# Finishing the last tile of the last sum in quarter-width pieces: its matmuls, statistics and semaphore in the layers stage

A Trainium2 kernel in raw Bass, reviewed for correctness before it was run.

## The reference

~~~python
import numpy as np
import jax
import jax.numpy as jnp
def _softmax(x, axis=-1):
    return jax.nn.softmax(x, axis=axis)
def _gelu(x):
    return jax.nn.gelu(x, approximate=True)
def _silu(x):
    return jax.nn.silu(x)
def _sigmoid(x):
    return jax.nn.sigmoid(x)
def _layernorm(x, axis=-1, eps=1e-05):
    m = jnp.mean(x, axis=axis, keepdims=True)
    v = jnp.var(x, axis=axis, keepdims=True)
    return (x - m) / jnp.sqrt(v + eps)
def _scatter_add(tgt, idx, src, axis=0):
    return tgt.at[idx].add(src)
def _segment_sum(src, seg, n):
    return jax.ops.segment_sum(src, seg, n)
kernel_name = 'mk_gnn_resnorm_d4_gnn_r8_872fdf'
def setup_inputs(seed: int=0):
    np.random.seed(seed)
    _w = jnp.asarray
    def _rec_inputs():
        import jax
        import jax.numpy as jnp
        _gk = jax.random.key(seed)
        x = -7.329e-05 + 0.9999 * jax.random.normal(jax.random.fold_in(_gk, 1), (1250, 1024), jnp.float32)
        _s = jax.random.randint(jax.random.fold_in(_gk, 2), (10000,), 0, 1250, jnp.int32)
        _d = jax.random.randint(jax.random.fold_in(_gk, 3), (10000,), 0, 1250, jnp.int32)
        _loop = jnp.arange(1250, dtype=jnp.int32)
        src = jnp.concatenate([_s, _d, _loop])
        dst = jnp.concatenate([_d, _s, _loop])
        _o = jnp.argsort(dst, stable=True)
        src = src[_o]
        dst = dst[_o]
        edge_weight = -0.000130211 + 0.031236 * jax.random.normal(jax.random.fold_in(_gk, 13), (21250,), jnp.float32)
        return (x, src, dst, edge_weight)
    x, src, dst, edge_weight = _rec_inputs()
    def _L0_gnn_setup():
        import jax, jax.numpy as jnp
        import numpy as np
        INDIM = 1024
        OUTDIM = 1024
        NNZ = 8192
        N = 6250
        key = jax.random.key(seed)
        k1, k2, k3, k4, k5 = jax.random.split(key, 5)
        x = jax.random.normal(k1, (N, INDIM), dtype=jnp.float32)
        stdv = np.sqrt(6.0 / (INDIM + OUTDIM))
        nnz_weight = jax.random.uniform(k2, (NNZ,), dtype=jnp.float32, minval=-stdv, maxval=stdv)
        bias = jax.random.normal(k3, (OUTDIM,), dtype=jnp.float32) * 0.02
        row = jax.random.randint(k4, (NNZ,), 0, OUTDIM, dtype=jnp.int64)
        col = jax.random.randint(k5, (NNZ,), 0, INDIM, dtype=jnp.int64)
        edge_index = jnp.stack([row, col])
        return {'x': x, 'nnz_weight': nnz_weight, 'bias': bias, 'edge_index': edge_index}
    _L0_gnn_all = _L0_gnn_setup()
    _L0_gnn_in = {k: v for k, v in _L0_gnn_all.items() if k in ('bias',)}
    del _L0_gnn_all
    def _L1_gnn_setup():
        import jax, jax.numpy as jnp
        import numpy as np
        N = 2500
        E = 40000
        IN = 1024
        HID = 256
        H = 4
        D = HID // H
        OUT = 1024
        EPS = 1e-06
        NEG_SLOPE = 0.2
        key = jax.random.key(seed)
        ks = jax.random.split(key, 8)
        x = jax.random.normal(ks[0], (N, IN), dtype=jnp.float32)
        edge_index = jax.random.randint(ks[1], (2, E), 0, N, dtype=jnp.int64)
        s = 0.02
        return {'x': x, 'edge_index': edge_index, 'rms_w': jnp.ones((IN,), dtype=jnp.float32), 'W_down': jax.random.normal(ks[2], (IN, HID), dtype=jnp.float32) * s, 'Wl': jax.random.normal(ks[3], (HID, HID), dtype=jnp.float32) * s, 'Wr': jax.random.normal(ks[4], (HID, HID), dtype=jnp.float32) * s, 'att': jax.random.normal(ks[5], (H, D), dtype=jnp.float32) * s, 'W_up': jax.random.normal(ks[6], (HID, OUT), dtype=jnp.float32) * s}
    _L1_gnn_all = _L1_gnn_setup()
    _L1_gnn_in = {k: v for k, v in _L1_gnn_all.items() if k in ('rms_w', 'W_down', 'Wl', 'Wr', 'att', 'W_up')}
    del _L1_gnn_all
    def _L2_gnn_setup():
        import jax, jax.numpy as jnp
        import numpy as np
        N_NODES = 1250
        N_EDGES = 20000
        DIM = 1024
        key = jax.random.key(seed)
        k1, k2, k3 = jax.random.split(key, 3)
        x = jax.random.normal(k1, (N_NODES, DIM), dtype=jnp.float32)
        edge_index = jax.random.randint(k2, (2, N_EDGES), 0, N_NODES, dtype=jnp.int64)
        W = jax.random.normal(k3, (DIM, DIM), dtype=jnp.float32) * (1.0 / np.sqrt(DIM))
        b = jnp.zeros((DIM,), dtype=jnp.float32)
        return {'x': x, 'edge_index': edge_index, 'W': W, 'b': b}
    _L2_gnn_all = _L2_gnn_setup()
    _L2_gnn_in = {k: v for k, v in _L2_gnn_all.items() if k in ('W', 'b')}
    del _L2_gnn_all
    def _L3_gnn_setup():
        import jax, jax.numpy as jnp
        import numpy as np
        N_NODES = 3125
        N_EDGES = 50000
        D = 1024
        def _sage_layer(h, edge_src, edge_dst, deg_inv, W_self, W_neigh, b):
            msg = h[edge_src]
            agg = jax.ops.segment_sum(msg, edge_dst, num_segments=h.shape[0])
            mean = agg * deg_inv[:, None]
            return h @ W_self + mean @ W_neigh + b
        key = jax.random.key(seed)
        ks = jax.random.split(key, 8)
        s = 1.0 / np.sqrt(D)
        return {'x': jax.random.normal(ks[0], (N_NODES, D), dtype=jnp.float32), 'edge_src': jax.random.randint(ks[1], (N_EDGES,), 0, N_NODES, dtype=jnp.int32), 'edge_dst': jax.random.randint(ks[2], (N_EDGES,), 0, N_NODES, dtype=jnp.int32), 'W_self0': jax.random.normal(ks[3], (D, D), dtype=jnp.float32) * s, 'W_neigh0': jax.random.normal(ks[4], (D, D), dtype=jnp.float32) * s, 'b0': jnp.zeros((D,), dtype=jnp.float32), 'W_self1': jax.random.normal(ks[5], (D, D), dtype=jnp.float32) * s, 'W_neigh1': jax.random.normal(ks[6], (D, D), dtype=jnp.float32) * s, 'b1': jnp.zeros((D,), dtype=jnp.float32)}
    _L3_gnn_all = _L3_gnn_setup()
    _L3_gnn_in = {k: v for k, v in _L3_gnn_all.items() if k in ('W_self0', 'W_neigh0', 'b0', 'W_self1', 'W_neigh1', 'b1')}
    del _L3_gnn_all
    return {'x': x, 'src': src, 'dst': dst, 'edge_weight': edge_weight, 'L0_gnn_bias': _L0_gnn_in['bias'], 'L1_gnn_rms_w': _L1_gnn_in['rms_w'], 'L1_gnn_W_down': _L1_gnn_in['W_down'], 'L1_gnn_Wl': _L1_gnn_in['Wl'], 'L1_gnn_Wr': _L1_gnn_in['Wr'], 'L1_gnn_att': _L1_gnn_in['att'], 'L1_gnn_W_up': _L1_gnn_in['W_up'], 'L2_gnn_W': _L2_gnn_in['W'], 'L2_gnn_b': _L2_gnn_in['b'], 'L3_gnn_W_self0': _L3_gnn_in['W_self0'], 'L3_gnn_W_neigh0': _L3_gnn_in['W_neigh0'], 'L3_gnn_b0': _L3_gnn_in['b0'], 'L3_gnn_W_self1': _L3_gnn_in['W_self1'], 'L3_gnn_W_neigh1': _L3_gnn_in['W_neigh1'], 'L3_gnn_b1': _L3_gnn_in['b1']}
def reference(x, src, dst, edge_weight, L0_gnn_bias, L1_gnn_rms_w, L1_gnn_W_down, L1_gnn_Wl, L1_gnn_Wr, L1_gnn_att, L1_gnn_W_up, L2_gnn_W, L2_gnn_b, L3_gnn_W_self0, L3_gnn_W_neigh0, L3_gnn_b0, L3_gnn_W_self1, L3_gnn_W_neigh1, L3_gnn_b1):
    import jax
    import jax.numpy as jnp
    def _L0_gnn_ref(x, nnz_weight, bias, edge_index):
        import jax, jax.numpy as jnp
        import numpy as np
        INDIM = 1024
        OUTDIM = 1024
        NNZ = 8192
        N = 6250
        row, col = (edge_index[0], edge_index[1])
        W = jnp.zeros((OUTDIM, INDIM), dtype=nnz_weight.dtype).at[row, col].add(nnz_weight)
        return x @ W.T + bias
    def _L1_gnn_ref(x, edge_index, rms_w, W_down, Wl, Wr, att, W_up):
        import jax, jax.numpy as jnp
        import numpy as np
        N = 2500
        E = 40000
        IN = 1024
        HID = 256
        H = 4
        D = HID // H
        OUT = 1024
        EPS = 1e-06
        NEG_SLOPE = 0.2
        n = x.shape[0]
        ms = jnp.mean(jnp.square(x), axis=-1, keepdims=True)
        x = x * jax.lax.rsqrt(ms + EPS) * rms_w
        x = x @ W_down
        loop = jnp.arange(n, dtype=edge_index.dtype)
        src = jnp.concatenate([edge_index[0], loop])
        dst = jnp.concatenate([edge_index[1], loop])
        xl = (x @ Wl).reshape(n, H, D)
        xr = (x @ Wr).reshape(n, H, D)
        msg = xl[src] + xr[dst]
        act = jnp.where(msg > 0, msg, NEG_SLOPE * msg)
        e = jnp.einsum('ehd,hd->eh', act, att)
        m = jax.ops.segment_max(e, dst, num_segments=n)
        p = jnp.exp(e - m[dst])
        denom = jax.ops.segment_sum(p, dst, num_segments=n)
        alpha = p / (denom[dst] + 1e-16)
        out = jax.ops.segment_sum(alpha[..., None] * xl[src], dst, num_segments=n)
        out = out.reshape(n, HID)
        return out @ W_up
    def _L2_gnn_ref(x, edge_index, W, b):
        import jax, jax.numpy as jnp
        import numpy as np
        N_NODES = 1250
        N_EDGES = 20000
        DIM = 1024
        n = x.shape[0]
        loops = jnp.arange(n, dtype=edge_index.dtype)
        src = jnp.concatenate([edge_index[0], loops])
        dst = jnp.concatenate([edge_index[1], loops])
        deg = jax.ops.segment_sum(jnp.ones_like(dst, dtype=x.dtype), dst, num_segments=n)
        dinv = jnp.where(deg > 0, jax.lax.rsqrt(deg), jnp.zeros_like(deg))
        norm = dinv[src] * dinv[dst]
        h = x @ W
        msg = h[src] * norm[:, None]
        out = jax.ops.segment_sum(msg, dst, num_segments=n) + b
        return jax.nn.relu(out)
    def _L3_gnn_ref(x, edge_src, edge_dst, W_self0, W_neigh0, b0, W_self1, W_neigh1, b1):
        import jax, jax.numpy as jnp
        import numpy as np
        N_NODES = 3125
        N_EDGES = 50000
        D = 1024
        def _sage_layer(h, edge_src, edge_dst, deg_inv, W_self, W_neigh, b):
            msg = h[edge_src]
            agg = jax.ops.segment_sum(msg, edge_dst, num_segments=h.shape[0])
            mean = agg * deg_inv[:, None]
            return h @ W_self + mean @ W_neigh + b
        N = x.shape[0]
        deg = jax.ops.segment_sum(jnp.ones_like(edge_dst, dtype=x.dtype), edge_dst, num_segments=N)
        deg_inv = 1.0 / jnp.maximum(deg, 1.0)
        h = jax.nn.relu(_sage_layer(x, edge_src, edge_dst, deg_inv, W_self0, W_neigh0, b0))
        out = _sage_layer(h, edge_src, edge_dst, deg_inv, W_self1, W_neigh1, b1)
        return out
    edge_index = jnp.stack([src, dst])
    x = _layernorm(x + _L0_gnn_ref(x, edge_weight, L0_gnn_bias, edge_index), axis=-1)
    x = _layernorm(x + _L1_gnn_ref(x, edge_index, L1_gnn_rms_w, L1_gnn_W_down, L1_gnn_Wl, L1_gnn_Wr, L1_gnn_att, L1_gnn_W_up), axis=-1)
    x = _layernorm(x + _L2_gnn_ref(x, edge_index, L2_gnn_W, L2_gnn_b), axis=-1)
    x = _layernorm(x + _L3_gnn_ref(x, src, dst, L3_gnn_W_self0, L3_gnn_W_neigh0, L3_gnn_b0, L3_gnn_W_self1, L3_gnn_W_neigh1, L3_gnn_b1), axis=-1)
    return x
_drawn_inputs = setup_inputs
def setup_inputs(seed=0):
    import zlib
    import numpy as np
    out = dict(_drawn_inputs(seed))
    spreads = {'L1_gnn_rms_w': (1.0, 0.6),
     'L2_gnn_b': (0.0, 0.1),
     'L3_gnn_b0': (0.0, 0.1),
     'L3_gnn_b1': (0.0, 0.1)}
    factors = {'L1_gnn_W_down': 3.25,
     'L1_gnn_Wl': 3.272,
     'L1_gnn_Wr': 8.0,
     'L1_gnn_att': 8.0,
     'L1_gnn_W_up': 3.268}
    for name, (base, spread) in spreads.items():
        noise = np.random.default_rng([zlib.crc32(name.encode()), seed]).standard_normal(out[name].shape)
        drawn = base * np.exp(spread * noise) if base else spread * noise
        out[name] = jnp.asarray(drawn.astype(out[name].dtype))
    for name, factor in factors.items():
        out[name] = (out[name] * factor).astype(out[name].dtype)
    return out
~~~

## The kernel before

This version passed the check below.

Parts that the change does not touch are left out, as marked.

~~~python
from contextlib import ExitStack
import concourse.bass as bass
from concourse import mybir
DT = mybir.dt
F32, F32R, I32 = DT.float32, DT.float32r, DT.int32
ALU = mybir.AluOpType
ACT = mybir.ActivationFunctionType
AX = mybir.AxisListType
P = 128
NODES, EDGES = 1250, 21250
FEAT, HID, HEADS = 1024, 256, 4
HEAD_DIM = HID // HEADS
BLOCKS = -(-NODES // P)
ROWS = BLOCKS * P
KB = FEAT // P
HALF = 512
PART = P // 2
QUAD = HALF // P
PAIR = 2 * P
SUB = 55
SUBS = -(-NODES // SUB)
SUB_TILES = 8
WINDOW = SUB_TILES * P
GROUP = 32
ROW_GROUPS = 6
FINE = 8
ROW_FINES = GROUP // FINE * ROW_GROUPS
ROW_EDGES = GROUP * ROW_GROUPS
ROUNDS = -(-P * ROW_EDGES // WINDOW)
EDGES_HELD = (ROUNDS + 1) * WINDOW + P * ROW_EDGES
CELL = 11
CELL_VIEW = 2 * P
CELL_COLS = CELL * BLOCKS
BATCH = 4
BATCHES = -(-NODES // (CELL * BATCH))
CELLS = BATCH * BATCHES
WEIGHT_BATCHES = -(-FEAT // (CELL * BATCH))
CLEARED_BY_POOL = WEIGHT_BATCHES // 2
CELL_ROUNDS = -(-P * ROW_EDGES // CELL_VIEW)
FIELDS = 3
KH = HID // P
QUADS = SUB_TILES // QUAD
FAR_EDGE = 32768.0
NO_NODE = 4 * ROWS
EPS = 1e-5
RMS_EPS = 1e-6
SLOPE = 0.2
BOUND = 40.0
BIG_ROOT = 2.0 ** 50
LINE = 16
class Memory:
    def __init__(self, nc, ctx, stage):
        self.nc, self.ctx, self.stage, self.named, self.gathered, self.gaps = nc, ctx, stage, [], [], 0
    def sb(self, name, shape, dtype=F32, side=None):
        return self.ctx.enter_context(self.nc.sbuf_tensor(f"{self.stage}_{name}", shape, dtype, side=side))
# ... lines 56 to 58 left out
    def ps(self, name, shape):
        return self.ctx.enter_context(self.nc.psum_tensor(f"{self.stage}_{name}", shape, F32))
    def sem(self, name):
        self.named.append(self.ctx.enter_context(self.nc.semaphore(f"{self.stage}_{name}")))
# ... lines 63 to 210 left out
def build_graph(nc, g, edge_fields, wt_d, w_hi, w_lo, xt_first, xt_d):
    COUNT_LAG = 1
# ... lines 213 to 217 left out
    with nc.Fori(0, rounds), ExitStack() as ctx:
# ... lines 219 to 280 left out
        def _(dve):
# ... lines 282 to 289 left out
            dve.drain()
            nc.vector.tensor_copy(part, fields[:, :, 1]).then_inc(part_made, 1)
            dve.wait_ge(fields_turned, 4)
            for n, held in enumerate((edge_key, edge_src)):
# ... lines 294 to 448 left out
class WeightSplit:
# ... lines 450 to 477 left out
    def wait(self, pe, k):
        pe.wait_ge(self.raw_free, k + 1)
def product(nc, out, hi, lo, split, width=FEAT):
    step = min(width, HALF)
    for k in range(split.blocks):
        split.wait(nc.tensor, k)
        for t, (x, w) in enumerate(((hi, split.hi), (hi, split.lo), (lo, split.hi))):
            for a in range(0, width, step):
# ... lines 486 to 489 left out
class Norm:
# ... lines 491 to 495 left out
    def root(self, act, nc, g, n):
        act.wait_ge(self.var_ready, n)
        nc.scalar.activation(self.rstd[:, :], self.mean_var[:, 1:2], ACT.Sqrt, bias=g["eps"][:, :])\
            .then_inc(self.std_ready, 1)
    def program(self, dve, nc, out, x, n):
        for h in range(2):
            nc.vector.bn_stats(self.stats[:, h, :], x[:, h * HALF:(h + 1) * HALF])
        dve.drain()
        nc.vector.bn_aggr(self.mean_var[:, :], self.stats[:, :, :]).then_inc(self.var_ready, 1)
        dve.wait_ge(self.std_ready, n)
        nc.vector.reciprocal(self.rstd[:, :], self.rstd[:, :])
# ... lines 507 to 509 left out
def front_stage(nc, g, io, w_hi, w_lo, xt_first, x1_d, xl_d, xr_d, loop_d, best, summed, first_src, first_got,
                dst_wide):
    EARLY, CLEAR = BLOCKS - 3, 4
    LAST_ROW, OWN_ROWS = (BLOCKS - 1) * P, 56
    with ExitStack() as ctx:
# ... lines 515 to 595 left out
        def _(sp):
# ... lines 597 to 611 left out
            def store_heads(tile):
# ... lines 613 to 616 left out
                for d, part in zip(xr_d, xr):
                    sp.dma_start(rows(d, tile), part[:, u, :].bitcast(F32)).then_inc(xr_stored[u], 16)
                sp.wait_ge(s["xr_whole"], tile + 1)
                if tile < BLOCKS - 1:
# ... lines 621 to 815 left out
        def _(dve):
# ... lines 817 to 827 left out
            def finish(tile):
# ... lines 829 to 834 left out
                dve.wait_ge(s["multiplied"], tile + 1)
                nc.vector.tensor_tensor(y[:, u, :], y_ps[:, :], x[:, u, :], ALU.add).then_inc(s["y_ps_free"], 1)
                dve.drain()
                norm.program(dve, nc, y[:, u, :], y[:, u, :], tile + 1).then_inc(s["normed"], 1)
            def scale_down(tile):
                u = tile % 2
# ... lines 841 to 977 left out
def attention_stage(nc, g, src_d, dst_d, xl_d, xr_d, best, summed, x1_d, mixed_d, fetched, first_src, first_got,
                    dst_wide):
    UNITS = QUADS * KH
    LAST = SUBS * UNITS
    RAWS = len(fetched.raw)
    FETCH_VISITS, SPLIT_VISITS = (4, 4, 5, 5, 6, 9, 12, 15, 18, 21), (5, 6, 8, 9, 11, 12, 14, 15, 17, 18)
    GOT = 7
    STORE_LAG, AHEAD_VISIT, AHEAD_NEEDS = 5, 17, -(-len(fetched.mixed) * P // SUB)
    rounds = nc.values_load(g["rounds"][0:1, 1:2], min_val=1, max_val=ROUNDS)
    with nc.Fori(0, rounds) as again, ExitStack() as ctx:
# ... lines 988 to 1038 left out
        AHEAD_LOADS = 16 * (len(fetched.x) + len(fetched.mixed))
# ... lines 1040 to 1054 left out
        def _(sp):
            def load(j):
# ... lines 1057 to 1076 left out
                for part in range(2):
                    sp.dma_start(xr[j % 3][part * PART:part * PART + held, :].bitcast(F32),
                                 xr_d[part][j * SUB:j * SUB + held, :]).then_inc(xr_ready[j % 3], 16)
            def fetch(k):
                if k >= RAWS:
# ... lines 1082 to 1149 left out
        def _(pe):
            def messages(i):
# ... lines 1152 to 1161 left out
                for t in range(QUAD):
                    nc.tensor.matmul(message_ps[b][:, t * P:(t + 1) * P], held(j, a)[:, t, k * P:(k + 1) * P],
                                     g["ident"][:, :], is_transpose=True, start=(t == 0), stop=False,
                                     skip_group_check=True)
                if i % UNITS == 0:
                    pe.wait_ge(xr_ready[s], 32 * (j // 3 + 1))
                nc.tensor.matmul(message_ps[b][:, :], xr[s][:, k * P:(k + 1) * P],
                                 hot_t[s][:, a * HALF:(a + 1) * HALF], start=False, stop=True,
                                 skip_group_check=True).then_inc(message_ready, 1)
            def score(i):
                j, a, k = i // UNITS, i % UNITS // KH, i % KH
                pe.wait_ge(bent_ready, i + 1)
                nc.tensor.matmul(row_ps[j % 2][:, :], g["att_rows"][:, k, (1 - a) * HEADS:(1 - a) * HEADS + P],
                                 bent[i % 3][:, :], start=(i % UNITS == 0), stop=(i % UNITS == UNITS - 1),
                                 skip_group_check=True).then_inc(scored, 1)
            def spread(j, u):
                i = j * UNITS + u
# ... lines 1179 to 1182 left out
                nc.tensor.matmul(spread_ps[u % 2][:, :], picked(g, *pair_of(u)), score_rows[:, :],
                                 start=True, stop=True).then_inc(spread_out, 1)
            def take_shift(j):
                pe.wait_ge(shift_ready, j + 1)
                for a in range(QUADS):
                    last = nc.tensor.matmul(row_ps[j % 2][:, :], shift[j % 2][:, (1 - a) * HEADS:(1 - a) * HEADS + P],
                                            hot_t[j % 3][:, a * HALF:(a + 1) * HALF], start=False,
                                            stop=(a == QUADS - 1), skip_group_check=True)
                last.then_inc(shifted, 1)
            def turn(j):
                pe.wait_ge(shifted_out, j + 1)
                for t in range(QUAD):
                    last = nc.tensor.matmul(row_ps[j % 2][:, t * P:(t + 1) * P], shifted_rows[:, t * P:(t + 1) * P],
                                            g["ident"][:, :], is_transpose=True, start=(t == 0),
                                            stop=(t == QUAD - 1), skip_group_check=True)
                last.then_inc(turned, 1)
            def mix(j, tiles):
# ... lines 1200 to 1258 left out
        def _(act):
# ... lines 1260 to 1277 left out
            def keep_sums(j):
                b = j % 2
                by_part = keep[b][:, :].rearrange("p (k t) -> p t k", t=2)
                for part in range(2):
                    last = nc.scalar.activation(by_part[:, part, :], fall[b][part * PART:part * PART + SUB, :], ACT.Exp)
                last.then_inc(keep_ready, 1)
            def take_shifted(j):
# ... lines 1285 to 1291 left out
            def high(n):
                k, columns = n // 2, slice(n % 2 * HALF, (n % 2 + 1) * HALF)
                act.wait_ge(raw_ready[k % RAWS], 16 * (k // RAWS + 1))
                nc.scalar.activation(fetched.hi[k][:, columns], fetched.raw[k % RAWS][:, columns], ACT.Copy)\
                    .then_inc(w_high_ready, 1)
            mark_far(0)
            find_nodes(0)
            for i in range(LAST + 2 * UNITS):
# ... lines 1300 to 1317 left out
                if q == 3 and 1 <= j <= SUBS:
                    take_shifted(j - 1)
            norm.root(act, nc, g, 1)
        @block.vector
        def _(dve):
# ... lines 1323 to 1361 left out
            def weigh(j, half):
                b, tiles = j % 2, slice(half * QUAD, (half + 1) * QUAD)
                if half == 0:
                    dve.wait_ge(exp_ready, j + 1)
# ... lines 1366 to 1391 left out
            def low(n):
                k, columns = n // 2, slice(n % 2 * HALF, (n % 2 + 1) * HALF)
                dve.wait_ge(w_high_ready, n + 1)
                nc.vector.tensor_tensor(fetched.lo[k][:, columns], fetched.raw[k % RAWS][:, columns],
                                        fetched.hi[k][:, columns].bitcast(F32), ALU.subtract).then_inc(w_low_ready, 1)
            def finish_ahead():
                dve.wait_ge(ahead_loaded, AHEAD_LOADS)
# ... lines 1399 to 1403 left out
                for a in range(2):
                    nc.vector.bn_stats(norm.stats[:, a, :], first_x[:, a * HALF:(a + 1) * HALF])
                dve.drain()
                nc.vector.bn_aggr(norm.mean_var[:, :], norm.stats[:, :, :]).then_inc(norm.var_ready, 1)
            def normalise_ahead():
                dve.wait_ge(norm.std_ready, 1)
                nc.vector.reciprocal(norm.rstd[:, :], norm.rstd[:, :])
                dve.drain()
                nc.vector.tensor_scalar(first_x[:, :], first_x[:, :], norm.mean_var[:, 0:1], norm.rstd[:, :],
                                        ALU.subtract, ALU.mult)
                dve.drain()
# ... lines 1415 to 1452 left out
class Fetched:
    def __init__(self, m, io):
# ... lines 1455 to 1461 left out
        self.rows = [rows(io["L1_gnn_W_up"], k) for k in range(KH)] + [rows(io["L2_gnn_W"], k) for k in range(KB)]
        self.hi = [t[:, :] for t in self.up_hi + self.w_hi]
        self.lo = [t[:, :] for t in self.up_lo + self.w_lo]
GCN, GCN_SUM, SELF, NEIGH, HIDDEN_SUM, SELF_NEXT, NEIGH_NEXT, LAST_SUM = range(8)
def layers_stage(nc, g, io, mixed_d, x1_d, x2_d, x3_d, self_d, hidden_d, out_d, fetched):
    DENSE, SUMS, TURNED = (GCN, SELF, NEIGH, SELF_NEXT, NEIGH_NEXT), (GCN_SUM, HIDDEN_SUM, LAST_SUM), (SELF, SELF_NEXT)
    PHASES, LAST = 8, BLOCKS - 1
    MIXED_SLOTS, UP_SLOTS, UP_AHEAD, MIXED_AHEAD = len(fetched.mixed), 3, 2, 3
    SPLIT, RAWS = len(fetched.w_hi), len(fetched.raw)
    WEIGHTS = {SELF: io["L3_gnn_W_self0"], NEIGH: io["L3_gnn_W_neigh0"], SELF_NEXT: io["L3_gnn_W_self1"],
               NEIGH_NEXT: io["L3_gnn_W_neigh1"]}
    STORED = {GCN: x2_d, GCN_SUM: x3_d, SELF: self_d, HIDDEN_SUM: hidden_d, SELF_NEXT: self_d, LAST_SUM: out_d}
    NORMED = (GCN, GCN_SUM, LAST_SUM)
    BIASES = {GCN_SUM: io["L2_gnn_b"], SELF: io["L3_gnn_b0"], SELF_NEXT: io["L3_gnn_b1"]}
    EVEN, ODD = range(0, BLOCKS, 2), range(1, BLOCKS, 2)
    SIDE_LOADS = ([(GCN_SUM, 0), (SELF, 0)] + [(HIDDEN_SUM, t) for t in EVEN] + [(SELF_NEXT, 0)]
                  + [(LAST_SUM, t) for t in EVEN])
    REST_LOADS = ([(GCN_SUM, t) for t in range(BLOCKS)] + [(HIDDEN_SUM, t) for t in ODD]
                  + [(SELF_NEXT, t) for t in range(BLOCKS)] + [(LAST_SUM, t) for t in ODD])
    def unit(phase, t):
        return phase * BLOCKS + t
    def output(phase, t):
        return list(STORED).index(phase) * BLOCKS + t
    def turn_number(phase, t):
        return (0 if phase == GCN else 1 + TURNED.index(phase)) * BLOCKS + t
    def sum_number(phase, t):
        return SUMS.index(phase) * BLOCKS + t
    def raw_number(phase, k):
        return KB - SPLIT + list(WEIGHTS).index(phase) * KB + k if phase in WEIGHTS else k - SPLIT
    with ExitStack() as ctx:
        m = Memory(nc, ctx, "layers")
        parts_hi = m.sb("parts_hi", [P, BLOCKS - KH, FEAT], F32R)
        parts_lo = m.sb("parts_lo", [P, BLOCKS - KH, FEAT], F32R)
        hi = [parts_hi[:, t, :] for t in range(BLOCKS - KH)] + [t[:, :] for t in fetched.up_hi]
        lo = [parts_lo[:, t, :] for t in range(BLOCKS - KH)] + [t[:, :] for t in fetched.up_lo]
        w_hi = [t[:, :] for t in fetched.w_hi + [m.sb(f"w_hi{k}", [P, FEAT], F32R) for k in range(SPLIT, KB)]]
        w_lo = [t[:, :] for t in fetched.w_lo + [m.sb(f"w_lo{k}", [P, FEAT], F32R) for k in range(SPLIT, KB)]]
        raw = [t[:, :] for t in fetched.raw]
        x, mixed = fetched.x, fetched.mixed
        y = [m.sb(f"y{s}", [P, FEAT]) for s in range(2)]
        side = m.sb("side", [P, FEAT])
        rest = m.sb("rest", [P, FEAT])
        counts = [m.sb(f"counts{s}", [P, BLOCKS, P], F32R) for s in range(2)]
        mixed_hi = [m.sb(f"mixed_hi{s}", [P, KH, P], F32R) for s in range(2)]
        mixed_lo = [m.sb(f"mixed_lo{s}", [P, KH, P], F32R) for s in range(2)]
        norm = Norm(m)
        up_ps = m.ps("up_ps", [P, FEAT])
        turn_ps = m.ps("turn_ps", [P, KB * P])
        y_ps = [m.ps(f"y_ps{s}", [P, FEAT]) for s in range(2)]
        x_ready, counts_ready = m.sems("x_ready"), m.sems("counts_ready")
        mixed_ready, up_ready = m.sems("mixed_ready", MIXED_SLOTS), m.sems("up_ready", UP_SLOTS)
        raw_ready, y_stored = m.sems("raw_ready", RAWS), m.sems("y_stored")
        m.gathered = raw_ready + y_stored
        side_ready, side_free, rest_ready, rest_free, loop_added, half_summed, half_normed = (
            m.sem(n) for n in "side_ready side_free rest_ready rest_free loop_added half_summed half_normed".split())
        w_high_ready, w_low_ready, w_free, parts_free = (
            m.sem(n) for n in "w_high_ready w_low_ready w_free parts_free".split())
        mixed_turned, mixed_high, mixed_low, up_multiplied, up_free = (
            m.sem(n) for n in "mixed_turned mixed_high mixed_low up_multiplied up_free".split())
        turned, turned_high, turned_low, multiplied, dense_high, y_ps_free, y_ready = (
            m.sem(n) for n in "turned turned_high turned_low multiplied dense_high y_ps_free y_ready".split())
        def up_tile(t):
            return (x[0], x[1], rest)[t % UP_SLOTS][:, :]
        def mixed_turn(t):
            if t < MIXED_AHEAD:
                return y_ps[1][:, t % 2 * HALF:t % 2 * HALF + KH * P]
            return turn_ps[:, t % 2 * HALF:t % 2 * HALF + KH * P]
        def normed_up(t):
            return (x[0] if t == 0 else y[t % 2])[:, :]
        def stored(engine, phase, t):
            o = output(phase, t)
            engine.wait_ge(y_stored[o % 2], 16 * (o // 2 + 1))
        block = m.block(gpsimd_works=True)
        @block.sync
        def _(sp):
            def load_mixed(t):
                sp.wait_ge(mixed_turned, t - MIXED_SLOTS + 1)
                sp.dma_start(mixed[t % MIXED_SLOTS][:, :], rows(mixed_d, t)).then_inc(mixed_ready[t % MIXED_SLOTS], 16)
            def load_up(t):
                if t >= UP_SLOTS:
                    sp.wait_ge(up_free, t - UP_SLOTS + 1)
                if t == UP_SLOTS:
                    stored(sp, GCN, 0)
                    sp.wait_ge(turned, 1)
                sp.dma_start(up_tile(t), rows(x1_d, t)).then_inc(up_ready[t % UP_SLOTS], 16)
            def load_counts(phase, t):
                c = sum_number(phase, t)
                if c >= 2:
                    before = c - 2
                    sp.wait_ge(multiplied, unit(SUMS[before // BLOCKS], before % BLOCKS) + 1)
                sp.dma_start(counts[c % 2][:, :, :].rearrange("p b n -> p (b n)").bitcast(F32),
                             rows(g["counts_d"], t)).then_inc(counts_ready[c % 2], 16)
            def load_x(phase, t):
# ... lines 1555 to 1562 left out
            def load_bias(phase):
                before = SIDE_LOADS.index((phase, 0))
                if before:
                    sp.wait_ge(side_free, before)
                sp.dma_start(side[:, :], BIASES[phase].partition_broadcast(P)).then_inc(side_ready, 16)
            def load_rest(phase, t):
                before = REST_LOADS.index((phase, t))
                if before:
                    sp.wait_ge(rest_free, before)
                else:
                    sp.wait_ge(up_free, BLOCKS)
                source = GCN if phase == GCN_SUM else GCN_SUM
                stored(sp, source, t)
                sp.dma_start(rest[:, :], rows(STORED[source], t)).then_inc(rest_ready, 16)
            def load_self(phase, t):
                stored(sp, SELF if phase == HIDDEN_SUM else SELF_NEXT, t)
                if t % 2:
                    sp.wait_ge(rest_free, REST_LOADS.index((phase, t)))
                    sp.dma_start(rest[:, :], rows(self_d, t)).then_inc(rest_ready, 16)
                else:
                    sp.wait_ge(side_free, SIDE_LOADS.index((phase, t)))
                    sp.dma_start(side[:, :], rows(self_d, t)).then_inc(side_ready, 16)
            load_up(UP_SLOTS - 1)
            load_bias(GCN_SUM)
# ... lines 1587 to 1618 left out
        def _(pool):
# ... lines 1620 to 1649 left out
            for h in range(2):
                pool.wait_ge(half_normed, h + 1)
                pool.dma_start(rows(out_d, LAST)[:, h * HALF:(h + 1) * HALF], y[o % 2][:, h * HALF:(h + 1) * HALF])\
                    .then_inc(y_stored[o % 2], 16)
# ... lines 1654 to 1656 left out
        def _(pe):
# ... lines 1658 to 1695 left out
            def multiply(phase, t, blocks):
# ... lines 1697 to 1702 left out
                for k in blocks:
                    if t == 0 and (phase != GCN or k >= SPLIT):
                        pe.wait_ge(w_low_ready, raw_number(phase, k) + 1)
                    for p, (rows_in, w) in enumerate(((hi, w_hi), (hi, w_lo), (lo, w_hi))):
                        for a in (0, HALF):
                            last = nc.tensor.matmul(y_ps[n % 2][:, a:a + HALF], rows_in[t][:, k * P:(k + 1) * P],
                                                    w[k][:, a:a + HALF], start=(k == 0 and p == 0),
                                                    stop=(k == KB - 1 and p == 2))
                    if phase in TURNED and t == LAST and k < KB - 1:
                        last.then_inc(w_free, 1)
                if blocks[-1] == KB - 1:
                    last.then_inc(multiplied, 1)
            def add_up(phase, t, tiles):
                n, c = unit(phase, t), sum_number(phase, t)
                if tiles[0] == 0:
                    if phase == GCN_SUM:
                        pe.wait_ge(loop_added, t + 1)
                    else:
                        pe.wait_ge(counts_ready[c % 2], 16 * (c // 2 + 1))
                    pe.wait_ge(y_ps_free, n - 1)
                for k in tiles:
                    if t == 0 and k == LAST:
                        pe.wait_ge(y_ps_free, n)
                    for part in (hi, lo):
                        for a in (0, HALF):
                            last = nc.tensor.matmul(y_ps[n % 2][:, a:a + HALF], counts[c % 2][:, k, :],
                                                    part[k][:, a:a + HALF], start=(k == 0 and part is hi),
                                                    stop=(k == LAST and part is lo))
                    if t == LAST and k == 0:
                        last.then_inc(parts_free, 1)
                if tiles[-1] == LAST:
                    last.then_inc(multiplied, 1)
            def add_up_last():
                n, c = unit(LAST_SUM, LAST), sum_number(LAST_SUM, LAST)
                pe.wait_ge(counts_ready[c % 2], 16 * (c // 2 + 1))
                pe.wait_ge(y_ps_free, n - 1)
                for a in (0, HALF):
                    for k in range(BLOCKS):
                        for part in (hi, lo):
                            last = nc.tensor.matmul(y_ps[n % 2][:, a:a + HALF], counts[c % 2][:, k, :],
                                                    part[k][:, a:a + HALF], start=(k == 0 and part is hi),
                                                    stop=(k == LAST and part is lo))
                    last.then_inc(half_summed, 1)
            def fill(n):
                for _ in range(n):
                    nc.tensor.matmul(y_ps[0][:, 0:HALF], fetched.up_hi[0][:, 0:P], fetched.up_lo[0][:, 0:HALF],
                                     start=True, stop=True)
            pe.sem_inc(mixed_turned, 1)
            pe.sem_inc(up_multiplied, 1)
            turn_mixed(1)
            turn(GCN, 0)
            turn_mixed(2)
            fill(4)
            multiply_up(1)
            for t in range(BLOCKS):
                multiply(GCN, t, range(KB // 2))
                if t + UP_AHEAD < BLOCKS:
                    multiply_up(t + UP_AHEAD)
                if t < LAST:
                    turn(GCN, t + 1)
                multiply(GCN, t, range(KB // 2, KB))
                if t + MIXED_AHEAD < BLOCKS:
                    turn_mixed(t + MIXED_AHEAD)
            for phase in range(1, PHASES):
                for t in range(BLOCKS):
                    if (phase, t) == (LAST_SUM, LAST):
                        add_up_last()
                    elif phase in SUMS:
                        add_up(phase, t, range(BLOCKS // 2))
                        if t == LAST and phase + 1 in TURNED:
                            turn(phase + 1, 0)
                        add_up(phase, t, range(BLOCKS // 2, BLOCKS))
                    else:
                        multiply(phase, t, range(KB // 2))
                        if phase in TURNED and t < LAST:
                            turn(phase, t + 1)
                        multiply(phase, t, range(KB // 2, KB))
        @block.scalar
        def _(act):
# ... lines 1782 to 1799 left out
            def take_turned(phase, t):
# ... lines 1801 to 1805 left out
                elif phase in TURNED:
                    act.wait_ge(multiplied, unit(phase, 0))
                nc.scalar.activation(hi[t], turn_ps[:, :], ACT.Copy).then_inc(turned_high, 1)
            def take_dense(phase, t):
                n = unit(phase, t)
                act.wait_ge(multiplied, n + 1)
                scale = g["root"][:, t:t + 1] if phase == GCN else 1.0
                nc.scalar.activation(hi[t], y_ps[n % 2][:, :], ACT.Copy, scale=scale).then_inc(dense_high, 1)
            act.sem_inc(mixed_high, 1)
            act.sem_inc(norm.std_ready, 1)
            take_mixed(1)
            take_turned(GCN, 0)
            take_mixed(2)
            for k in range(SPLIT, KB):
                weight_high(GCN, k)
            norm.root(act, nc, g, 2)
            for t in range(BLOCKS):
                if t < LAST:
                    take_turned(GCN, t + 1)
                if t + UP_AHEAD < BLOCKS:
                    norm.root(act, nc, g, t + UP_AHEAD + 1)
                take_dense(GCN, t)
                if t + MIXED_AHEAD < BLOCKS:
                    take_mixed(t + MIXED_AHEAD)
            for phase in range(1, PHASES):
                for t in range(BLOCKS):
                    if phase in SUMS and t == LAST and phase + 1 in TURNED:
                        take_turned(phase + 1, 0)
                    if phase in NORMED:
                        norm.root(act, nc, g, NORMED.index(phase) * BLOCKS + t + 1)
                    if phase + 1 in TURNED and t < KB:
                        weight_high(phase + 1, t)
# ... lines 1838 to 1845 left out
        def _(dve):
# ... lines 1847 to 1856 left out
            def take_turned(phase, t):
                dve.wait_ge(turned_high, turn_number(phase, t) + 1)
                nc.vector.tensor_tensor(lo[t], turn_ps[:, :], hi[t].bitcast(F32), ALU.subtract).then_inc(turned_low, 1)
            def take_dense(phase, t):
                n = unit(phase, t)
                dve.wait_ge(dense_high, (DENSE.index(phase) // 2) * BLOCKS + t + 1)
                scale = g["root"][:, t:t + 1] if phase == GCN else 1.0
                nc.vector.scalar_tensor_tensor(out=lo[t], in0=y_ps[n % 2][:, :], scalar=scale, in1=hi[t].bitcast(F32),
                                               op0=ALU.mult, op1=ALU.subtract).then_inc(y_ps_free, 1)
            def add_loops(t):
                dve.wait_ge(counts_ready[t % 2], 16 * (t // 2 + 1))
                nc.vector.tensor_tensor(counts[t % 2][:, t, :], counts[t % 2][:, t, :].bitcast(F32), g["ident"][:, :],
                                        ALU.add).then_inc(loop_added, 1)
            def output_slot(phase, t):
                o = output(phase, t)
# ... lines 1872 to 1876 left out
            def normalise(phase, t, out):
                norm.program(dve, nc, out, out, NORMED.index(phase) * BLOCKS + t + 1).then_inc(y_ready, 1)
            def finish_up(t):
                out = output_slot(GCN, t)
# ... lines 1881 to 1886 left out
            def finish_gcn(t):
                n = unit(GCN_SUM, t)
                out = output_slot(GCN_SUM, t)
                dve.wait_ge(side_ready, 16 * (SIDE_LOADS.index((GCN_SUM, 0)) + 1))
                dve.wait_ge(rest_ready, 16 * (REST_LOADS.index((GCN_SUM, t)) + 1))
                dve.wait_ge(multiplied, n + 1)
                nc.vector.scalar_tensor_tensor(out=out, in0=y_ps[n % 2][:, :], scalar=g["root"][:, t:t + 1],
                                               in1=side[:, :], op0=ALU.mult, op1=ALU.add).then_inc(y_ps_free, 1)
                dve.drain()
                if t == LAST:
                    dve.sem_inc(side_free, 1)
                nc.vector.scalar_tensor_tensor(out=out, in0=out, scalar=0.0, in1=rest[:, :], op0=ALU.max,
                                               op1=ALU.add).then_inc(rest_free, 1)
                dve.drain()
                normalise(GCN_SUM, t, out)
            def finish_self(phase, t):
                n = unit(phase, t)
                out = output_slot(phase, t)
                dve.wait_ge(side_ready, 16 * (SIDE_LOADS.index((phase, 0)) + 1))
                dve.wait_ge(multiplied, n + 1)
                nc.vector.tensor_tensor(out, y_ps[n % 2][:, :], side[:, :], ALU.add).then_inc(y_ps_free, 1)
                dve.drain()
                if t == LAST:
                    dve.sem_inc(side_free, 1)
                if phase == SELF_NEXT:
                    dve.wait_ge(rest_ready, 16 * (REST_LOADS.index((phase, t)) + 1))
                    nc.vector.tensor_tensor(out, out, rest[:, :], ALU.add).then_inc(rest_free, 1)
                    dve.drain()
                dve.sem_inc(y_ready, 1)
            def finish_sum(phase, t):
                n = unit(phase, t)
                out = output_slot(phase, t)
                if t % 2:
                    dve.wait_ge(rest_ready, 16 * (REST_LOADS.index((phase, t)) + 1))
                    own = rest
                else:
                    dve.wait_ge(side_ready, 16 * (SIDE_LOADS.index((phase, t)) + 1))
                    own = side
                dve.wait_ge(multiplied, n + 1)
                nc.vector.scalar_tensor_tensor(out=out, in0=y_ps[n % 2][:, :], scalar=g["inverse"][:, t:t + 1],
                                               in1=own[:, :], op0=ALU.mult, op1=ALU.add).then_inc(y_ps_free, 1)
                dve.drain()
                dve.sem_inc(rest_free if t % 2 else side_free, 1)
                if phase == HIDDEN_SUM:
                    nc.vector.tensor_scalar(out, out, 0.0, None, ALU.max).then_inc(y_ready, 1)
                else:
                    normalise(phase, t, out)
            def finish_last():
                n, number = unit(LAST_SUM, LAST), len(NORMED) * BLOCKS
                out = output_slot(LAST_SUM, LAST)
                dve.wait_ge(rest_ready, 16 * (REST_LOADS.index((LAST_SUM, LAST)) + 1))
                for h in range(2):
                    columns = slice(h * HALF, (h + 1) * HALF)
                    dve.wait_ge(half_summed, h + 1)
                    nc.vector.scalar_tensor_tensor(out=out[:, columns], in0=y_ps[n % 2][:, columns],
                                                   scalar=g["inverse"][:, LAST:LAST + 1], in1=rest[:, columns],
                                                   op0=ALU.mult, op1=ALU.add)
                    dve.drain()
                    nc.vector.bn_stats(norm.stats[:, h, :], out[:, columns])
                dve.drain()
                nc.vector.bn_aggr(norm.mean_var[:, :], norm.stats[:, :, :]).then_inc(norm.var_ready, 1)
                dve.wait_ge(norm.std_ready, number)
                nc.vector.reciprocal(norm.rstd[:, :], norm.rstd[:, :])
                dve.drain()
                for h in range(2):
                    columns = slice(h * HALF, (h + 1) * HALF)
                    nc.vector.tensor_scalar(out[:, columns], out[:, columns], norm.mean_var[:, 0:1], norm.rstd[:, :],
                                            ALU.subtract, ALU.mult).then_inc(half_normed, 1)
            dve.sem_inc(mixed_low, 1)
            dve.sem_inc(up_free, 1)
            dve.sem_inc(norm.var_ready, 1)
            dve.sem_inc(y_ready, 1)
            take_mixed(1)
            take_turned(GCN, 0)
            take_mixed(2)
            weight_low(GCN, SPLIT)
            finish_up(1)
            for k in range(SPLIT + 1, KB):
                weight_low(GCN, k)
            for t in range(BLOCKS):
                if t < LAST:
                    take_turned(GCN, t + 1)
                if t + UP_AHEAD < BLOCKS:
                    finish_up(t + UP_AHEAD)
                else:
                    add_loops(t + UP_AHEAD - BLOCKS)
                take_dense(GCN, t)
                if t + MIXED_AHEAD < BLOCKS:
                    take_mixed(t + MIXED_AHEAD)
            for phase in range(1, PHASES):
                for t in range(BLOCKS):
                    if phase in SUMS and t == LAST and phase + 1 in TURNED:
                        take_turned(phase + 1, 0)
                    if phase == GCN_SUM:
                        finish_gcn(t)
                    if (phase, t) == (LAST_SUM, LAST):
                        finish_last()
# ... lines 1984 to 1998 left out
def graph_layers(nc, io, out):
    def dram(name, shape):
        return nc.dram_tensor(name, shape, F32, kind="Internal").ap()
    x1_d, x2_d, x3_d = (dram(f"x{n}_d", [ROWS, FEAT]) for n in (1, 2, 3))
    self_d, hidden_d = dram("self_d", [ROWS, FEAT]), dram("hidden_d", [ROWS, FEAT])
    xl_d, mixed_d = dram("xl_d", [ROWS, HID]), dram("mixed_d", [ROWS, HID])
    xr_d = [dram(f"xr_{x}_d", [ROWS, HID]) for x in ("hi", "lo")]
    loop_d = dram("loop_d", [ROWS, HEADS])
    wt_d = dram("wt_d", [WEIGHT_BATCHES * BATCH * CELL, ROWS])
# ... lines 2008 to 2067 left out
def kernel(**inputs):
# ... lines 2069 to 2072 left out
    def pad(a, size, value):
        return np.concatenate([a, np.full(size - a.shape[0], value, a.dtype)])
    def columns(a):
        return np.ascontiguousarray(a.reshape(-1, P).T)
    dst_held = pad(edges["dst"], EDGES_HELD, NO_NODE)
# ... lines 2078 to 2080 left out
    arrays = {
# ... lines 2082 to 2086 left out
        "edge_fields": np.stack([dst_held, src_held, weight_held.view(np.int32)], axis=1),
        "rms_cols": columns(np.asarray(inputs["L1_gnn_rms_w"])),
        "att_cols": columns(np.asarray(inputs["L1_gnn_att"]).reshape(-1)),
    }
    arrays["L1_gnn_att"] = np.ascontiguousarray(np.asarray(inputs["L1_gnn_att"]).reshape(-1))
# ... lines 2092 to 2096 left out
    io = {n: nc.dram_tensor(f"in_{n}", a.shape, mybir.dt.from_np(a.dtype), kind="ExternalInput").ap()
          for n, a in arrays.items()}
    out = nc.dram_tensor("out", (ROWS, FEAT), F32, kind="ExternalOutput").ap()
# ... lines 2100 to 2103 left out
~~~

## The change

The last output tile has no later work to hide behind, so its residual add and statistics are to start sooner. `add_up_last` now finishes the sum in four 256-column pieces instead of two of 512, and signals each through `quarter_summed`. `finish_last` scales, adds and takes `bn_stats` on each piece while the tensor engine sums the next, keeping four statistics records in a new `last_stats` buffer. Two pieces share a PSUM bank, so only the first matmul in each bank carries `start`; the second piece overwrites because its written-bits are already clear.

~~~diff
--- before.py
+++ after.py
@@ -1504,17 +1504,18 @@
         counts = [m.sb(f"counts{s}", [P, BLOCKS, P], F32R) for s in range(2)]
         mixed_hi = [m.sb(f"mixed_hi{s}", [P, KH, P], F32R) for s in range(2)]
         mixed_lo = [m.sb(f"mixed_lo{s}", [P, KH, P], F32R) for s in range(2)]
         norm = Norm(m)
+        last_stats = m.sb("last_stats", [P, FEAT // PAIR, 6])
         up_ps = m.ps("up_ps", [P, FEAT])
         turn_ps = m.ps("turn_ps", [P, KB * P])
         y_ps = [m.ps(f"y_ps{s}", [P, FEAT]) for s in range(2)]
         x_ready, counts_ready = m.sems("x_ready"), m.sems("counts_ready")
         mixed_ready, up_ready = m.sems("mixed_ready", MIXED_SLOTS), m.sems("up_ready", UP_SLOTS)
         raw_ready, y_stored = m.sems("raw_ready", RAWS), m.sems("y_stored")
         m.gathered = raw_ready + y_stored
-        side_ready, side_free, rest_ready, rest_free, loop_added, half_summed, half_normed = (
-            m.sem(n) for n in "side_ready side_free rest_ready rest_free loop_added half_summed half_normed".split())
+        side_ready, side_free, rest_ready, rest_free, loop_added, quarter_summed, half_normed = (
+            m.sem(n) for n in "side_ready side_free rest_ready rest_free loop_added quarter_summed half_normed".split())
         w_high_ready, w_low_ready, w_free, parts_free = (
             m.sem(n) for n in "w_high_ready w_low_ready w_free parts_free".split())
         mixed_turned, mixed_high, mixed_low, up_multiplied, up_free = (
             m.sem(n) for n in "mixed_turned mixed_high mixed_low up_multiplied up_free".split())
@@ -1735,15 +1736,17 @@
             def add_up_last():
                 n, c = unit(LAST_SUM, LAST), sum_number(LAST_SUM, LAST)
                 pe.wait_ge(counts_ready[c % 2], 16 * (c // 2 + 1))
                 pe.wait_ge(y_ps_free, n - 1)
-                for a in (0, HALF):
+                for a in range(0, FEAT, PAIR):
                     for k in range(BLOCKS):
                         for part in (hi, lo):
-                            last = nc.tensor.matmul(y_ps[n % 2][:, a:a + HALF], counts[c % 2][:, k, :],
-                                                    part[k][:, a:a + HALF], start=(k == 0 and part is hi),
-                                                    stop=(k == LAST and part is lo))
-                    last.then_inc(half_summed, 1)
+                            last = nc.tensor.matmul(y_ps[n % 2][:, a:a + PAIR], counts[c % 2][:, k, :],
+                                                    part[k][:, a:a + PAIR],
+                                                    start=(a % HALF == 0 and k == 0 and part is hi),
+                                                    stop=(a % HALF > 0 and k == LAST and part is lo),
+                                                    skip_group_check=True)
+                    last.then_inc(quarter_summed, 1)
             def fill(n):
                 for _ in range(n):
                     nc.tensor.matmul(y_ps[0][:, 0:HALF], fetched.up_hi[0][:, 0:P], fetched.up_lo[0][:, 0:HALF],
                                      start=True, stop=True)
@@ -1934,18 +1937,18 @@
             def finish_last():
                 n, number = unit(LAST_SUM, LAST), len(NORMED) * BLOCKS
                 out = output_slot(LAST_SUM, LAST)
                 dve.wait_ge(rest_ready, 16 * (REST_LOADS.index((LAST_SUM, LAST)) + 1))
-                for h in range(2):
-                    columns = slice(h * HALF, (h + 1) * HALF)
-                    dve.wait_ge(half_summed, h + 1)
+                for q in range(FEAT // PAIR):
+                    columns = slice(q * PAIR, (q + 1) * PAIR)
+                    dve.wait_ge(quarter_summed, q + 1)
                     nc.vector.scalar_tensor_tensor(out=out[:, columns], in0=y_ps[n % 2][:, columns],
                                                    scalar=g["inverse"][:, LAST:LAST + 1], in1=rest[:, columns],
                                                    op0=ALU.mult, op1=ALU.add)
                     dve.drain()
-                    nc.vector.bn_stats(norm.stats[:, h, :], out[:, columns])
-                dve.drain()
-                nc.vector.bn_aggr(norm.mean_var[:, :], norm.stats[:, :, :]).then_inc(norm.var_ready, 1)
+                    nc.vector.bn_stats(last_stats[:, q, :], out[:, columns])
+                dve.drain()
+                nc.vector.bn_aggr(norm.mean_var[:, :], last_stats[:, :, :]).then_inc(norm.var_ready, 1)
                 dve.wait_ge(norm.std_ready, number)
                 nc.vector.reciprocal(norm.rstd[:, :], norm.rstd[:, :])
                 dve.drain()
                 for h in range(2):
~~~

## The check

The check is the build for the chip, then a run in the instruction-level simulator with its race detector on. The run must end, and the outputs must be finite and agree with the reference within bounds. The ways it can end:

A. it passes
B. a data race: two accesses to the same memory (SBUF, PSUM or DRAM) that nothing orders, a PSUM bank conflict among them
C. a semaphore race: a wait that different increments can meet, or an increment or clear that is not ordered with a wait and can change what the wait sees
D. deadlock or hang: instructions wait on each other for ever, whether the build finds the cycle, the simulator stops, or the run times out
E. NaN or inf turns up in an output or on the way
F. wrong values: finite, but they differ from the reference by more than the check allows
G. a read of memory that was never written or still holds another tile's data, or an access out of bounds
H. the build refuses the kernel: no space, an operand or instruction that the hardware rules do not allow, or a check of the builder such as low-precision accumulation
I. the chip stops the program with an error

## The review, before the run

**Geometry.** `PAIR` is 256 and `FEAT` is 1024, so `range(0, FEAT, PAIR)` gives a = 0, 256, 512, 768. `unit(LAST_SUM, LAST)` is 7·10+9 = 79, so the target is `y_ps[1]`, 4 KiB per partition, which is two banks. PSUM is fully allocated: `up_ps` 2 banks, `turn_ps` 2, `y_ps` 4. Pieces 0 and 1 therefore lie in one bank, and pieces 2 and 3 in the next.

**PSUM sharing between engines (least trusted).** After piece 0 the PE runs `last.then_inc(quarter_summed, 1)` and goes straight on to the 20 matmuls of piece 1. Nothing in `add_up_last` waits on the vector engine after the initial `pe.wait_ge(y_ps_free, n - 1)`.

The vector engine passes `dve.wait_ge(quarter_summed, q + 1)` at q = 0. It then reads `y_ps[n % 2][:, columns]`, columns 0–255 of that same bank, on all 128 partitions. The PE is writing columns 256–511 of that bank on all 128 partitions. The columns are disjoint; the bank and the quadrants are not. Pieces 2 and 3 repeat this in the second bank.

The overlap is real in time. Twenty matmuls of 256 columns take at least about 2.1 µs at 2.4 GHz, while the vector read of 256 PSUM columns takes about 0.4 µs and can begin as piece 1 starts. The Trainium skill's PSUM page says a TensorE write and a VectorE access to one bank and quadrant collide even at disjoint columns, and tells kernels to guard by bank.

The previous version was safe here because each `HALF` was exactly one bank. Other code keeps the same spacing: `mixed_turn` steps slots by `HALF` although each uses only 256 columns. The remaining question is whether the race detector works per bank or per byte.

**Accumulation bits.** `start` is set only at a = 0 and a = 512, with k = 0 and `part is hi`. That clears the bits of the whole bank. Piece 1's first matmul then finds clear bits and overwrites; its other 19 add. No later `start` disturbs piece 0, so the sums are right. Piece 0 is read before `stop`. The hardware allows a synchronised mid-group read, and `skip_group_check=True` should keep the simulator quiet.

**Semaphores.** `quarter_summed` gets 4 increments against waits for 1, 2, 3 and 4, once, with one incrementer. `half_normed` still gets 2 for Pool's two stores. `var_ready` and `std_ready` still get one step each for this tile, and `number` = 30 is unchanged. No cycle appears: the PE never waits on `finish_last`.

**Reuse of `y_ps[1]`.** `y_ps_free >= 78` covers units 0–77, so unit 77, the last user of this buffer, has been read. Safe.

**Vector-engine order.** A `drain` stands between writing `out[:, columns]` and `bn_stats`. The next piece touches other columns and another `last_stats[:, q, :]` record. A `drain` precedes `bn_aggr`. Safe.

**`last_stats`.** Its shape is [128, 4, 6], and all four records are written before the aggregate reads them. The four counts are equal at 256, so mean and variance match up to rounding. `norm.stats` is simply unused for this tile.

**`rest` and `counts`.** Both are still awaited with the same values as before, and each matmul reads matching `PAIR` slices of `part[k]` and `y_ps`. Safe.

**Space.** The addition is 96 bytes per partition. The visible layers buffers are large, roughly 200 KiB with the fetched weights, so a refusal is possible but unlikely.

**Closing view.** Arithmetic, counts and shapes hold. The only ordering missing is between the PE's odd pieces and the vector engine's reads of the even pieces in the same bank, and no line of code supplies it.

A 0.23, B 0.64, C 0.01, D 0.01, E 0.01, F 0.02, G 0.02, H 0.05, I 0.01

Forecast: B

## The result

The version failed with a data race.

~~~text
PsumBankConflict: PSUM bank conflict (core 0): DVE READ(layers_y_ps1) and the earlier PE WRITE(layers_y_ps1) both use PSUM bank 6, partitions 0-31, and nothing orders them: the earlier instruction is PE instruction #6375 and engine DVE is only synchronized with PE instructions through #6355. Two engines may not access one 2048-byte PSUM bank within the same 32-partition quadrant at the same time, reads included and whether or not their bytes overlap (here partitions 0-127 on PE and 0-127 on DVE): the bank is one single-ported RAM per partition and the hardware does not arbitrate. On trn2 the NEFF runs to completion and NRT reports TRAINIUM_NC_ERROR_TYPE_PSUM_COLLISION (NRT_EXEC_COMPLETED_WITH_ERR, code 1004), a colliding read can return corrupted data and a colliding Activation or DVE write is mostly dropped; measured for every pairing of a PE write, an Activation read or write and a DVE read or write in one block, clean across quadrants and across banks. Order the two with a semaphore wait, or put them on different banks. (neuron-cc's scheduler fences such pairs, in a pass concourse does not run; Tile serializes the accesses to each PSUM bank.)
Prior Instruction I-12643 :  PE Matmult out=[dt.float32@layers_y_ps1_set+256:[[1024, 128], [1, 256]]] in=[dt.float32r@fetched_up_lo1_set+256:[[1024, 128], [1, 256]], dt.float32r@layers_counts1_set+1152:[[1280, 128], [1, 128]]] start_tensor_calc=False stop_tensor_calc=True tile_size=(128, 128) tile_position=(0, 0)  update:S[layers_quarter_summed]++1
Current Instruction I-13891 : DVE TensorScalarPtr wait:S[layers_quarter_summed]>=1 out=[dt.float32@layers_y1_set:[[1024, 128], [1, 256]]] in=[dt.float32@layers_y_ps1_set:[[1024, 128], [1, 256]], dt.float32@all_inverse_set+9:[[10, 128], [1, 1]], dt.float32@layers_rest_set:[[1024, 128], [1, 256]]] op0=AluOpType.mult reverse0=False op1=AluOpType.add reverse1=False apply_transpose=False is_tensor_scalar_addr=False is_scalar_tensor_tensor=True is_tensor_tensor_scan=False negate_second_output=False 
~~~

## The repair

A later version passed the same check. Against the failing version:

~~~diff
--- before.py
+++ after.py
@@ -1515,18 +1515,21 @@
         m.gathered = raw_ready + y_stored
         side_ready, side_free, rest_ready, rest_free, loop_added, quarter_summed, half_normed = (
             m.sem(n) for n in "side_ready side_free rest_ready rest_free loop_added quarter_summed half_normed".split())
         w_high_ready, w_low_ready, w_free, parts_free = (
             m.sem(n) for n in "w_high_ready w_low_ready w_free parts_free".split())
         mixed_turned, mixed_high, mixed_low, up_multiplied, up_free = (
             m.sem(n) for n in "mixed_turned mixed_high mixed_low up_multiplied up_free".split())
         turned, turned_high, turned_low, multiplied, dense_high, y_ps_free, y_ready = (
             m.sem(n) for n in "turned turned_high turned_low multiplied dense_high y_ps_free y_ready".split())
+        def quarter_of(a):
+            held = y_ps[unit(LAST_SUM, LAST) % 2] if a < HALF else turn_ps
+            return held[:, a % HALF * 2:a % HALF * 2 + PAIR]
         def up_tile(t):
             return (x[0], x[1], rest)[t % UP_SLOTS][:, :]
         def mixed_turn(t):
             if t < MIXED_AHEAD:
                 return y_ps[1][:, t % 2 * HALF:t % 2 * HALF + KH * P]
             return turn_ps[:, t % 2 * HALF:t % 2 * HALF + KH * P]
         def normed_up(t):
             return (x[0] if t == 0 else y[t % 2])[:, :]
         def stored(engine, phase, t):
@@ -1729,28 +1732,27 @@
                             last = nc.tensor.matmul(y_ps[n % 2][:, a:a + HALF], counts[c % 2][:, k, :],
                                                     part[k][:, a:a + HALF], start=(k == 0 and part is hi),
                                                     stop=(k == LAST and part is lo))
                     if t == LAST and k == 0:
                         last.then_inc(parts_free, 1)
                 if tiles[-1] == LAST:
                     last.then_inc(multiplied, 1)
             def add_up_last():
                 n, c = unit(LAST_SUM, LAST), sum_number(LAST_SUM, LAST)
+                pe.wait_ge(turned_low, (1 + len(TURNED)) * BLOCKS)
                 pe.wait_ge(counts_ready[c % 2], 16 * (c // 2 + 1))
                 pe.wait_ge(y_ps_free, n - 1)
                 for a in range(0, FEAT, PAIR):
                     for k in range(BLOCKS):
                         for part in (hi, lo):
-                            last = nc.tensor.matmul(y_ps[n % 2][:, a:a + PAIR], counts[c % 2][:, k, :],
-                                                    part[k][:, a:a + PAIR],
-                                                    start=(a % HALF == 0 and k == 0 and part is hi),
-                                                    stop=(a % HALF > 0 and k == LAST and part is lo),
-                                                    skip_group_check=True)
+                            last = nc.tensor.matmul(quarter_of(a), counts[c % 2][:, k, :],
+                                                    part[k][:, a:a + PAIR], start=(k == 0 and part is hi),
+                                                    stop=(k == LAST and part is lo))
                     last.then_inc(quarter_summed, 1)
             def fill(n):
                 for _ in range(n):
                     nc.tensor.matmul(y_ps[0][:, 0:HALF], fetched.up_hi[0][:, 0:P], fetched.up_lo[0][:, 0:HALF],
                                      start=True, stop=True)
             pe.sem_inc(mixed_turned, 1)
             pe.sem_inc(up_multiplied, 1)
             turn_mixed(1)
             turn(GCN, 0)
@@ -1929,25 +1931,25 @@
                 nc.vector.scalar_tensor_tensor(out=out, in0=y_ps[n % 2][:, :], scalar=g["inverse"][:, t:t + 1],
                                                in1=own[:, :], op0=ALU.mult, op1=ALU.add).then_inc(y_ps_free, 1)
                 dve.drain()
                 dve.sem_inc(rest_free if t % 2 else side_free, 1)
                 if phase == HIDDEN_SUM:
                     nc.vector.tensor_scalar(out, out, 0.0, None, ALU.max).then_inc(y_ready, 1)
                 else:
                     normalise(phase, t, out)
             def finish_last():
-                n, number = unit(LAST_SUM, LAST), len(NORMED) * BLOCKS
+                number = len(NORMED) * BLOCKS
                 out = output_slot(LAST_SUM, LAST)
                 dve.wait_ge(rest_ready, 16 * (REST_LOADS.index((LAST_SUM, LAST)) + 1))
                 for q in range(FEAT // PAIR):
                     columns = slice(q * PAIR, (q + 1) * PAIR)
                     dve.wait_ge(quarter_summed, q + 1)
-                    nc.vector.scalar_tensor_tensor(out=out[:, columns], in0=y_ps[n % 2][:, columns],
+                    nc.vector.scalar_tensor_tensor(out=out[:, columns], in0=quarter_of(q * PAIR),
                                                    scalar=g["inverse"][:, LAST:LAST + 1], in1=rest[:, columns],
                                                    op0=ALU.mult, op1=ALU.add)
                     dve.drain()
                     nc.vector.bn_stats(last_stats[:, q, :], out[:, columns])
                 dve.drain()
                 nc.vector.bn_aggr(norm.mean_var[:, :], last_stats[:, :, :]).then_inc(norm.var_ready, 1)
                 dve.wait_ge(norm.std_ready, number)
                 nc.vector.reciprocal(norm.rstd[:, :], norm.rstd[:, :])
                 dve.drain()
~~~

## Which parts matter

Each of these was run through the same check:

- only the part of the repair at lines 1524 to 1524 (from `def up_tile(t):`) of the failing version: failed with a data race, as before
- only the part of the repair at lines 1738 to 1738 (from `pe.wait_ge(counts_ready[c % 2], 16 * (c // 2 + 1))`) of the failing version: failed with a data race, as before
- the repair without its part at lines 1738 to 1738 (from `pe.wait_ge(counts_ready[c % 2], 16 * (c // 2 + 1))`) of the failing version: passed the check
- the repair without its part at lines 1743 to 1747 (from `last = nc.tensor.matmul(y_ps[n % 2][:, a:a + PAIR], counts[c % 2][:, k`) of the failing version: failed with a data race, as before
- the repair without its part at lines 1938 to 1938 (from `n, number = unit(LAST_SUM, LAST), len(NORMED) * BLOCKS`) of the failing version: passed the check

## Why

**The fault.** `add_up_last` cuts the last tile's sum into four pieces with `for a in range(0, FEAT, PAIR):`, so `a` is 0, 256, 512 and 768. The target is `y_ps[n % 2]` with n = 7·10 + 9 = 79, which is `y_ps[1]`. A bank holds 512 fp32 columns, so pieces 0 and 1 share one bank, and pieces 2 and 3 share the next.

After piece 0 the tensor engine runs `last.then_inc(quarter_summed, 1)` and goes straight on to piece 1. The vector engine passes `dve.wait_ge(quarter_summed, q + 1)` at q = 0 and reads columns 0–255. The tensor engine may then be writing columns 256–511 of the same bank, on the same 128 partitions. No wait orders the two.

**The message.** Each piece is 10 blocks × 2 parts = 20 matmuls. The tool names PE instruction #6375 and says DVE is synchronised only through #6355, exactly one piece earlier.

- The prior instruction writes `layers_y_ps1_set+256`. It reads `layers_counts1_set+1152`, which is 9·128, and `fetched_up_lo1_set+256`, which is `lo[9]`. It is therefore the last matmul of piece 1.
- The current instruction waits `S[layers_quarter_summed]>=1` and reads `layers_y_ps1_set` from column 0. It is q = 0.

The two byte ranges are disjoint. The bank and quadrants are not, and that is what the tool objects to. The version before the change used pieces of `HALF`, each exactly one bank.

**The repair.** `quarter_of` gives each piece a bank of its own: `y_ps[1]` at columns 0 and 512, then `turn_ps` at columns 0 and 512. The vector engine can now read one piece while the tensor engine writes the next in another bank. This cures the missing separation and does not merely silence the check.

- **The matmul lines are needed.** The repair without them failed with a data race, because piece 1 still lands beside piece 0.
- **The helper alone does nothing.** The part at line 1524 on its own failed, since nothing calls it.
- **The matching read, `in0=quarter_of(q * PAIR)`,** must follow the new layout, or three of the four pieces are read from the wrong place. No run isolates it.
- **The flags** change in the same part as the matmul target. With a bank per piece, no other piece's `start` clears the written-bits of its bank, so `start` on every piece belongs with the layout. Keeping the old flags there is not run.
- **The wait on `turned_low` was not needed to pass the check.** Alone it left the race, and the repair without it passed. Its threshold, 30, marks the last read of `turn_ps` by `take_turned`. The same instruction writes `lo[9]`, which `multiply` of that tile reads much earlier on the tensor engine, so an order should already exist. The exact wait is in left-out lines.
- **Dropping `n` in `finish_last`** is tidying; the repair without it passed.

The evidence does not settle whether a wait between pieces, in place of new banks, would pass; that is not run and would give up the overlap between pieces of one bank.

## On a chip

It should do harm on a chip too, since piece 1 starts at once and the read of piece 0 can fall inside it. The Trainium skill's page "PSUM — Partial Sum Buffer" says such a pair in one bank and quadrant raises a collision error (the run completes with status 1004) and can give the reader wrong data, even at disjoint columns. No chip run of this kernel is shown.

## The review in hindsight

The review was right and named the exact pair of accesses. The deciding step was to turn `PAIR` into banks and then look for a wait: "Nothing in `add_up_last` waits on the vector engine after the initial `pe.wait_ge(y_ps_free, n - 1)`." It also kept the accumulation-bit question apart from the collision question. By the written-bits rules the flags were sound, though no run compared their sums; the bank sharing was not.

Comparing with the old version helped as well: a `HALF` was exactly one bank, so the old semaphore at the end of each half was enough.

One weakness is that it left open "whether the race detector works per bank or per byte" and left 0.23 on a pass. The page it cited states the hazard by bank and quadrant, and `mixed_turn` spaces 256-column slots by `HALF`. The review had noted both, they pointed to the bank as the unit, and ending B of the check names a PSUM bank conflict.

## What to carry to other kernels

When a PSUM result is cut into finer pieces so that one engine drains a piece while the tensor engine fills the next, convert the piece width to bytes and count banks. Pieces under 2 KiB per partition that lie end to end can share a bank, and a semaphore that marks one piece done says nothing about the next piece's writes. Getting the `start` flags right for a shared bank settles the sums but not the collision. Look for PSUM that is idle at that point, check that every earlier access to it is ordered before the new writes, and give each piece its own bank, moving writes, reads and flags together.
